# A change to a kernel

A Trainium2 kernel in raw Bass. Each change is traced through the code before it is run; then its result is given, and at the end why.

## The inputs

From the reference program:

~~~python
kernel_name = 'mk_conv_preact_d2_conv_nchw512_9ce20b'
~~~

The reference program's inputs, by name, type and shape:

~~~text
x: float32 [8, 512, 128, 128]
L0_conv_Wa: float32 [64, 64]
L0_conv_ba: float32 [64]
L0_conv_Wb: float32 [64, 64]
L0_conv_bb: float32 [64]
L0_conv_Wv: float32 [64, 64]
L0_conv_bv: float32 [64]
L1_conv_bias: float32 [512]
L1_conv_up_filter: float32 [12]
L1_conv_down_filter: float32 [12]
~~~

## The kernel

This version passes the check below. Parts that the changes do not touch are left out, as marked.

~~~python
import concourse.bass as bass
from concourse import mybir
from contextlib import ExitStack
B, C, H, W = 8, 512, 128, 128
P = 128
HEAD = 64
HPU = P // HEAD
UNITS = B * C // P
CPB = C // P
GROUP = C // 32
NG = P // GROUP
EPS = 1e-5
WB = 4
NBLK = W // WB
BS = WB * H
RING = 4
XCH = 4
IMG = 8
NBAT = P // IMG
YRING = 4
LAG = 2
HALF = IMG // 2
TAPS = 12
UP = 2 * H + 10
REM = UP - 2 * P
RR = IMG * REM
DA, DB = 64, 69
DB0 = H - DB
DR = 5
SLOPE, CLAMP = 0.2, 256.0
GAIN = 2.0 ** 0.5
UPGAIN = 4.0
BIG = 3.0e38
N_SMALL = 22
def attention_then_filters(nc, x, WaT, ba, WbT, bb_, WvT, bv, bias, fup, fdn, out):
    fp32, bf16, fp16 = mybir.dt.float32, mybir.dt.bfloat16, mybir.dt.float16
    ALU, ACT, AX = mybir.AluOpType, mybir.ActivationFunctionType, mybir.AxisListType
# ... lines 38 to 41 left out
    with ctx:
        def sb(name, shape, dt=fp32):
            return ctx.enter_context(nc.sbuf_tensor(name, shape, dt))
        def pb(name, shape, dt=fp32):
            return ctx.enter_context(nc.psum_tensor(name, shape, dt))
        def sem(name):
            return ctx.enter_context(nc.semaphore(name))
        xc = sb("xc", [P, H * W])
        xh = sb("xh", [P, P, W])
        xc_wh = xc[:, :].rearrange("c (h w) -> c w h", w=W)
        xh_wc = xh[:, :, :].rearrange("h c w -> h w c")
# ... lines 53 to 61 left out
        bv_col = sb("bv_col", [P, 1])
# ... lines 63 to 77 left out
        wbs = sb("wbs", [P, P])
        wvs = sb("wvs", [P, P])
        wvh = sb("wvh", [P, P], bf16)
        bvs = sb("bvs", [P, 1])
# ... lines 82 to 85 left out
        m0, nm0, r0, nmr0, v0, t0 = (sc[:, i:i + 1] for i in range(6))
# ... lines 87 to 98 left out
        pt_ = [sb(f"pt{i}", [P, BS]) for i in range(2)]
        xb_ = [sb(f"xb{i}", [P, WB, P], bf16) for i in range(2)]
        ev_ = pe_
        tmax = [sb(f"tmax{i}", [P, WB, HPU], bf16) for i in range(2)]
        tspr = [sb(f"tspr{i}", [P, WB, HPU, HEAD], bf16) for i in range(2)]
        rinv = sb("rinv", [P, WB, HPU])
        zs_ = [t[:, :].rearrange("p (w h m) -> p w h m", w=WB, h=HPU) for t in pt_]
        sth = sb("sth", [P, NG, 4, 6])
        mvh = sb("mvh", [P, NG, 2])
# ... lines 108 to 111 left out
        xn = sb("xn", [P, IMG, W])
# ... lines 113 to 115 left out
        yb = sb("yb", [P, YRING, 2, UP])
        yc = sb("yc", [P, 2, 2, REM, IMG])
        yr = sb("yr", [RR, 2, UP])
        yrb = sb("yrb", [RR, 2, REM, IMG])
        z1 = sb("z1", [P, 2, 2, 2, HALF, H], fp16)
        zr = sb("zr", [RR, 2, H], fp16)
        ps = pb("ps", [P, 8, 512])
        b_ps = [ps[:, i, :] for i in (0, 1, 6, 7)]
        pt_ps = [ps[:, i, :] for i in (2, 3)]
        m_ps = ps[:, 4, 0:P]
        tiny = ps[:, 5, :]
        v_ps = b_ps[0:2]
# ... lines 128 to 139 left out
        s_xc = [sem(f"xc_piece{i}_loaded") for i in range(XCH)]
        s_xh = [sem(f"xh_loaded_{i}") for i in range(2)]
# ... lines 142 to 146 left out
        s_sq0 = sem("norm0_sqrt_ready")
        s_w = sem("scaled_weights_ready")
        s_bvp = sem("value_bias_product")
        s_b = sem("b_scores_in_psum")
        s_nblk = sem("block_max_ready")
        s_nm = sem("running_max_ready")
        s_p = sem("exp_b_ready")
        s_al = sem("alpha_ready")
        s_pt = sem("exp_b_transposed")
        s_ptc = sem("exp_b_transposed_copied")
        s_m = sem("block_sum_in_psum")
# ... lines 158 to 160 left out
        s_xbt = sem("xbar_t_ready")
        s_gp = sem("g_in_psum")
        s_g = sem("g_ready")
        s_xb = sem("xc_bf16_ready")
        s_vt = sem("v_transposed_in_psum")
        s_t = sem("v_max_ready")
        s_ts = sem("v_max_spread")
        s_v = sem("v_in_psum")
        s_e = sem("exp_v_ready")
        s_zz = sem("z_in_psum")
        s_zn = sem("z_normalised")
        s_x1 = sem("x1_written")
        s_gn1 = sem("norm1_stats_ready")
        s_gn1p = sem("norm1_averaged")
# ... lines 175 to 184 left out
        s_yq = sem("remainder_columns_kept")
# ... lines 186 to 189 left out
        s_dz = sem("down_rows_in_psum")
# ... lines 191 to 200 left out
        ZCREDIT = 4
        s_alone = sem("lone_waits")
        ACREDIT = 3
        DCREDIT = 2
        OCREDIT = 3
        ONE = 1
        YCREDIT = 2
        block = ctx.enter_context(nc.Block())
        def wait_alone(eng, semaphore, value):
            eng.wait_ge(semaphore, value)
            eng.sem_inc(s_alone, 1)
        def steps(eng, n, unroll, step):
            for r in range(unroll):
                step(r, r, lambda b: r >= b, lambda a: True)
            with eng.Fori(1, n // unroll - 1) as k:
                for r in range(unroll):
                    step(unroll * k + r, r, lambda b: True, lambda a: True)
            for r in range(unroll):
                step(n - unroll + r, r, lambda b: True, lambda a: r + a < unroll)
        @block.sync
        def _(sp):
            def load_xc(u):
                n = H * W // XCH
                for i in range(XCH):
                    sp.dma_start(xc[:, i * n:(i + 1) * n], x_ch[u, :, i * n:(i + 1) * n]).then_inc(s_xc[i], 16)
            def load_xh(u, j, par):
                sp.dma_start(xh[:, bass.ts(j, IMG), :], x_row[u, :, bass.ts(j, IMG), :]).then_inc(s_xh[par], 16)
            load_xc(0)
            sp.dma_start(f_up[:, :], fup.rearrange("(a n) -> a n", a=1).to_broadcast([P, TAPS])).then_inc(s_par, 16)
            sp.dma_start(f_dn[:, :], fdn.rearrange("(a n) -> a n", a=1).to_broadcast([P, TAPS])).then_inc(s_par, 16)
            sp.dma_start(bias_b[:, :], bias.rearrange("(a n) -> a n", a=1).to_broadcast([P, C])).then_inc(s_par, 16)
            sp.dma_start(bv_row[:, :].rearrange("a (t n) -> a t n", t=HPU),
                         bv.rearrange("(a t n) -> a t n", a=1, t=1).to_broadcast([1, HPU, HEAD])).then_inc(s_par, 16)
            sp.wait_ge(s_wz, 1)
            for h in range(HPU):
                d = slice(h * HEAD, (h + 1) * HEAD)
                for dst, src in ((wa2, WaT), (wb2, WbT), (wv2, WvT)):
                    sp.dma_start(dst[d, d], src).then_inc(s_par, 16)
                sp.dma_start(ba_diag[d, d], ba.rearrange("(a n) -> a n", a=1).to_broadcast([HEAD, HEAD])).then_inc(s_par, 16)
                sp.dma_start(bb_col[d, :], bb_.rearrange("(n a) -> n a", a=1)).then_inc(s_par, 16)
                sp.dma_start(bv_col[d, :], bv.rearrange("(n a) -> n a", a=1)).then_inc(s_par, 16)
            for i in range(REM):
                sp.dma_start(bias_r[i * IMG:(i + 1) * IMG, :], bias.rearrange("(t n) -> n t", n=IMG),
                             allow_slow_non_contiguous=True).then_inc(s_par, 16)
            sp.wait_ge(s_cst, 1)
            for j in range(NBAT):
                load_xh(0, j, j % 2)
            def unit(u, more):
                if more:
                    wait_alone(sp, s_v, NBLK * (u + 1))
                    wait_alone(sp, s_xb, NBLK * (u + 1))
                    load_xc(u + 1)
                def batch(j, par, before, after):
                    wait_alone(sp, s_o, 2 * (NBAT * u + j + 1) + OCREDIT)
                    sp.dma_start(out_row[u, :, bass.ts(j, IMG), :], xh[:, bass.ts(j, IMG), :]).then_inc(s_st[par], 16)
                    if before(1):
                        wait_alone(sp, s_st[1 - par], 16 * (NBAT // 2 * u + (j - 1) // 2 + 1))
                        if more:
                            load_xh(u + 1, j - 1, 1 - par)
                steps(sp, NBAT, 2, batch)
                wait_alone(sp, s_st[1], 16 * (NBAT // 2 * (u + 1)))
                if more:
                    load_xh(u + 1, NBAT - 1, 1)
            with sp.Fori(0, UNITS - 1) as u:
                unit(u, True)
            unit(UNITS - 1, False)
        @block.gpsimd
        def _(pool):
            yflat = xh[:, 0:TAPS * UP // W + 1, :].rearrange("p a b -> p (a b)")
            tflat = yb[:, :, :, :].rearrange("p a b c -> p (a b c)")
            nc.gpsimd.memset(wa2[:], 0.0)
            nc.gpsimd.memset(wb2[:], 0.0)
            nc.gpsimd.memset(wv2[:], 0.0)
            nc.gpsimd.memset(ba_diag[:], 0.0).then_inc(s_wz, 1)
            nc.gpsimd.memset(yflat, 0.0)
            nc.gpsimd.memset(tflat, 0.0)
            nc.gpsimd.memset(ident[:], 0.0)
            nc.gpsimd.memset(nident[:], 0.0)
            nc.gpsimd.memset(avg_c[:], 1.0 / GROUP).then_inc(s_zero, 1)
            pool.wait_ge(s_zero, 1)
            nc.gpsimd.affine_select(out=yflat[:, 0:TAPS * UP].rearrange("p (k u) -> p k u", k=TAPS),
                                    in_=yflat[:, 0:TAPS * UP].rearrange("p (k u) -> p k u", k=TAPS),
                                    compare_op=ALU.not_equal, fill=1.0, base=0,
                                    pattern=[[1, TAPS], [-1, UP]], channel_multiplier=2)
            nc.gpsimd.affine_select(out=tflat[:, 0:TAPS * DB].rearrange("p (k u) -> p k u", k=TAPS),
                                    in_=tflat[:, 0:TAPS * DB].rearrange("p (k u) -> p k u", k=TAPS),
                                    compare_op=ALU.not_equal, fill=1.0, base=-1,
                                    pattern=[[1, TAPS], [-2, DB]], channel_multiplier=1)
            mr = tflat[0:RR, TAPS * DB:TAPS * (DB + IMG * DR)].rearrange("p (k i q) -> p k i q", k=TAPS, i=IMG)
            o = TAPS * (DB + IMG * DR)
            mo = tflat[0:RR, o:o + IMG * REM].rearrange("p (i q) -> p i q", i=IMG)
            nc.gpsimd.affine_select(out=mr, in_=mr, compare_op=ALU.not_equal, fill=1.0, base=-IMG,
                                    pattern=[[IMG, TAPS], [-1, IMG], [-2 * IMG, DR]], channel_multiplier=1)
            nc.gpsimd.affine_select(out=mo, in_=mo, compare_op=ALU.not_equal, fill=1.0, base=0,
                                    pattern=[[-1, IMG], [-IMG, REM]], channel_multiplier=1)
            nc.gpsimd.affine_select(out=ident[:], in_=ident[:], compare_op=ALU.not_equal, fill=1.0, base=0,
                                    pattern=[[-1, P]], channel_multiplier=1)
            nc.gpsimd.affine_select(out=nident[:], in_=nident[:], compare_op=ALU.not_equal, fill=-1.0, base=0,
                                    pattern=[[-1, P]], channel_multiplier=1).then_inc(s_zero, 1)
            pool.wait_ge(s_zero, 2)
            a3 = avg_c[:].rearrange("p (g c) -> p g c", c=GROUP)
            nc.gpsimd.affine_select(out=a3, in_=a3, compare_op=ALU.is_ge, fill=0.0, base=0,
                                    pattern=[[-GROUP, NG], [0, GROUP]], channel_multiplier=1).then_inc(s_zero, 1)
            pool.wait_ge(s_zero, 3)
            nc.gpsimd.affine_select(out=a3, in_=a3, compare_op=ALU.is_ge, fill=0.0, base=GROUP - 1,
                                    pattern=[[GROUP, NG], [0, GROUP]], channel_multiplier=-1).then_inc(s_mask, 1)
            def spread(k, par):
                wait_alone(pool, s_t, k + 1)
                nc.gpsimd.tensor_copy(tspr[par][:], tmax[par][:].unsqueeze(3).to_broadcast([P, WB, HPU, HEAD])).then_inc(s_ts, 1)
            pool.sem_inc(s_yq, YRING)
            def clip_rows(g, par):
                wait_alone(pool, s_t1, IMG * (g + 1))
                nc.gpsimd.tensor_copy(t1r[:, par, :, :, :], t1[:, par, :, :, 2 * P:UP].rearrange("p t i q -> p t q i")).then_inc(s_tq, 1)
                for i in range(IMG):
                    v = yb[:, i % YRING, :, :]
                    wait_alone(pool, s_lr, IMG * g + i + 1)
                    nc.gpsimd.tensor_scalar(v[:, :, 0:2 * P], v[:, :, 0:2 * P], CLAMP, -CLAMP, ALU.min,
                                            ALU.max).then_inc(s_yc, 1)
                    nc.gpsimd.tensor_scalar(yc[:, par, :, :, i], v[:, :, 2 * P:UP], CLAMP, -CLAMP, ALU.min,
                                            ALU.max).then_inc(s_yq, 1)
            with pool.Fori(0, UNITS) as u:
                with pool.Fori(0, NBLK // 2) as k:
                    spread(NBLK * u + 2 * k, 0)
                    spread(NBLK * u + 2 * k + 1, 1)
                with pool.Fori(0, NBAT // 2) as j:
                    clip_rows(NBAT * u + 2 * j, 0)
                    clip_rows(NBAT * u + 2 * j + 1, 1)
        @block.scalar
        def _(act):
            act.sem_inc(s_y, YCREDIT)
            act.sem_inc(s_al, ACREDIT)
            def unit(u):
                act.wait_ge(s_var0, u + 1)
                act.activation(t0, v0, ACT.Sqrt).then_inc(s_sq0, 1)
                def exp_b(k, r, before, after):
                    now, last = slice(r, r + 1), slice((r - 1) % RING, (r - 1) % RING + 1)
                    act.wait_ge(s_nm, NBLK * u + k + 1)
                    act.activation(alpha[:, now], nrun[:, last], ACT.Exp, scale=-1.0,
                                   bias=nrun[:, now]).then_inc(s_al, 1)
                    act.activation(pe_[r % 2][:, :], b_ps[r], ACT.Exp, bias=bexp[:, now],
                                   accum_out=sblk[:, now]).then_inc(s_p, 1)
                    if before(1):
                        act.wait_ge(s_pt, NBLK * u + k)
                        act.activation(pt_[1 - r % 2][:, :], pt_ps[1 - r % 2], ACT.Copy).then_inc(s_ptc, 1)
                steps(act, NBLK, RING, exp_b)
                act.wait_ge(s_pt, NBLK * (u + 1))
                act.activation(pt_[1][:, :], pt_ps[1], ACT.Copy).then_inc(s_ptc, 1)
                def to_bf16(k, par):
                    act.activation(xb_[par][:, :, :], xc_wh[:, bass.ts(k, WB), :], ACT.Identity,
                                   bias=nm0).then_inc(s_xb, 1)
                def exp_v(k, r, before, after):
                    par = r % 2
                    if after(2):
                        act.wait_ge(s_vt, NBLK * u + k + 1)
                        to_bf16(k + 2, par)
                    act.wait_ge(s_v, NBLK * u + k + 1)
                    act.activation(ev_[par][:, :], v_ps[par], ACT.Exp, bias=bvs[:, 0:1]).then_inc(s_e, 1)
                to_bf16(0, 0)
                to_bf16(1, 1)
                steps(act, NBLK, RING, exp_v)
                act.wait_ge(s_var1, u + 1)
                act.activation(v1[:, :], v1[:, :], ACT.Sqrt).then_inc(s_sq1, 1)
                def t1_high(g, i, par):
                    act.wait_ge(s_s1, IMG * g + i + 1)
                    act.activation(t1[:, par, 0, i, :], s1_ps[:, 0:UP], ACT.Copy).then_inc(s_th, 1)
                def xn_high(j, par, gr):
                    act.activation(xn_2[:, par, 0, :, :], xh[:, bass.ts(j, IMG), :], ACT.Identity,
                                   scale=r1[:, bass.ds(gr, 1)], bias=nmr1[:, bass.ds(gr, 1)]).then_inc(s_xnh, 1)
                def down_high(g, half):
                    for c in range(2):
                        act.wait_ge(s_dz, 4 * g + 2 * half + c + 1)
                        act.activation(z1[:, half, 0, c, :, :].rearrange("p a b -> p (a b)"), dz_ps[c],
                                       ACT.Copy).then_inc(s_zh, 1)
                def remainder_high(g):
                    act.wait_ge(s_zrp, g + 1 + ONE)
                    act.activation(zr[:, 0, :], o_ps[0:RR, 0:H], ACT.Copy).then_inc(s_zrh, 1)
                def batch(j, par, before, after):
                    g = NBAT * u + j
                    c0 = (u % CPB) * P + j * IMG
                    for i in range(IMG):
                        act.wait_ge(s_yp, IMG * g + i + 1)
                        act.wait_ge(s_yq, IMG * g + i + 1)
                        act.activation(yb[:, i % YRING, :, :], y_ps[i % 2], ACT.Identity, scale=UPGAIN * GAIN,
                                       bias=bias_b[:, bass.ds(c0 + i, 1)]).then_inc(s_y, 1)
                        if after(1):
                            t1_high(g + 1, i, 1 - par)
                        if i == 0:
                            act.wait_ge(s_yrp, g + 1)
                            act.activation(yr[:, par, :], o_ps[0:RR, 0:UP], ACT.Identity, scale=UPGAIN * GAIN,
                                           bias=bias_r[:, bass.ds((u % CPB) * NBAT + j, 1)]).then_inc(s_yr, 1)
                        if i == LAG - 1 and before(1):
                            down_high(g - 1, 1)
                            remainder_high(g - 1)
                        if i == LAG and after(2):
                            xn_high(j + 2, par, (j + 2) // 2)
                        if i == HALF - 1 + LAG:
                            down_high(g, 0)
# ... lines 398 to 409 left out
        def _(dve):
            def c_stats(k):
                return nc.vector.bn_stats(stc[:, bass.ds(k, 1), :].rearrange("p a b -> p (a b)"), xc[:, bass.ts(k, 512)])
            dve.sem_inc(s_zn, ZCREDIT)
            dve.sem_inc(s_z1, DCREDIT)
            dve.sem_inc(s_o, OCREDIT)
            for started in (s_ma, s_zr):
                dve.sem_inc(started, ONE)
            n_par = 4 + 6 * HPU + REM
            dve.wait_ge(s_par, 16 * n_par)
# ... lines 420 to 463 left out
            def unit(u, more):
                n = [0]
                def link(ins):
                    ins.then_inc(s_small, 1)
                    n[0] += 1
                    wait_alone(dve, s_small, N_SMALL * u + n[0])
# ... lines 470 to 486 left out
                nc.vector.memset(nrun[:, RING - 1:RING], BIG)
                nc.vector.memset(mrun[:], 0.0).then_inc(s_w, 1)
                dve.wait_ge(s_bvp, u + 1)
                link(nc.vector.tensor_tensor(bvs[:], tiny[:, 4:5], bv_col[:], ALU.add))
                link(nc.vector.tensor_tensor(bbs[:], tiny[:, 5:6], bb_col[:], ALU.add))
                def add_block(bb, r):
                    now = slice(r % RING, r % RING + 1)
                    dve.wait_ge(s_m, bb + 1)
                    dve.wait_ge(s_al, bb + 1 + ACREDIT)
                    dve.wait_ge(s_ma, bb + ONE)
                    nc.vector.scalar_tensor_tensor(srun[:], srun[:], alpha[:, now], sblk[:, now], ALU.mult, ALU.add)
                    nc.vector.scalar_tensor_tensor(mrun[:], mrun[:], alpha[:, now], m_ps,
                                                   ALU.mult, ALU.add).then_inc(s_ma, 1)
                def max_b(k, r, before, after):
                    bb = NBLK * u + k
                    now, last = slice(r, r + 1), slice((r - 1) % RING, (r - 1) % RING + 1)
                    dve.wait_ge(s_b, bb + 1)
                    nc.vector.tensor_reduce(nblk[:, r % 2:r % 2 + 1], b_ps[r], AX.X, ALU.max,
                                            negate=True).then_inc(s_nblk, 1)
                    dve.wait_ge(s_nblk, 2 * bb + 1)
                    dve.wait_ge(s_al, bb - 2 + ACREDIT)
                    nc.vector.scalar_tensor_tensor(nrun[:, now], nblk[:, r % 2:r % 2 + 1], bbs[:, 0:1],
                                                   nrun[:, last], ALU.subtract, ALU.min).then_inc(s_nblk, 1)
                    dve.wait_ge(s_nblk, 2 * bb + 2)
                    nc.vector.tensor_tensor(bexp[:, now], nrun[:, now], bbs[:], ALU.add).then_inc(s_nm, 1)
                    if before(3):
                        add_block(bb - 3, r - 3)
                steps(dve, NBLK, RING, max_b)
                for k in range(NBLK - 3, NBLK):
                    add_block(NBLK * u + k, k)
                wait_alone(dve, s_ma, NBLK * (u + 1) + ONE)
                link(nc.vector.reciprocal(rsum[:], srun[:]))
                nc.vector.tensor_scalar(xbar[:], mrun[:], rsum[:], None, ALU.mult).then_inc(s_xbar, 1)
                dve.wait_ge(s_xbp, u + 1)
                for h in range(HPU):
                    d = slice(h * HEAD, (h + 1) * HEAD)
                    last = nc.vector.tensor_scalar(xbart[d, d], tiny[d, d], r0[d, :], nmr0[d, :], ALU.mult, ALU.add)
                last.then_inc(s_xbt, 1)
                dve.wait_ge(s_gp, u + 1)
                nc.vector.tensor_tensor(gaug[:, :, 0:HEAD], tiny[:, P:2 * P].rearrange("p (h m) -> p h m", h=HPU),
                                        ba_diag[:].rearrange("p (h m) -> p h m", h=HPU), ALU.add).then_inc(s_g, 1)
                def add_z(k, par):
                    bb = NBLK * u + k
                    dve.wait_ge(s_zz, bb + 1)
                    nc.vector.reciprocal(rinv[:].rearrange("p w h -> p (w h)"),
                                         z_ps[par][:, :, HEAD:HPU * (HEAD + 1):HEAD + 1]).then_inc(s_zn, 1)
                    dve.wait_ge(s_zn, 2 * bb + 1 + ZCREDIT)
                    zv = z_ps[par][:, :, 0:HPU * (HEAD + 1)].rearrange("p w (h m) -> p w h m", h=HPU)[:, :, :, 0:HEAD]
                    nc.vector.tensor_tensor(zs_[par][:], zv, rinv[:].unsqueeze(3).to_broadcast([P, WB, HPU, HEAD]),
                                            ALU.mult).then_inc(s_zn, 1)
                    dve.wait_ge(s_zn, 2 * bb + 2 + ZCREDIT)
                    xv = xh_wc[:, bass.ts(k, WB), :]
                    nc.vector.tensor_tensor(xv, xv, zs_[par][:].rearrange("p w h m -> p w (h m)"),
                                            ALU.add).then_inc(s_x1, 1)
                def max_v(k, r, before, after):
                    par = r % 2
                    dve.wait_ge(s_vt, NBLK * u + k + 1)
                    nc.vector.tensor_reduce(tmax[par][:].rearrange("p w h -> p (w h)"),
                                            vt_ps[par].rearrange("p (a n) -> p a n", n=HEAD), AX.X,
                                            ALU.max).then_inc(s_t, 1)
                    if before(2):
                        add_z(k - 2, par)
                steps(dve, NBLK, RING, max_v)
                add_z(NBLK - 2, 0)
                add_z(NBLK - 1, 1)
                wait_alone(dve, s_x1, NBLK * (u + 1))
                for gr in range(NG):
                    for q in range(4):
                        c = gr * GROUP + q * 4
# ... lines 556 to 560 left out
                link(nc.vector.tensor_tensor(v1[:], mvh[:, :, 0], mvh[:, :, 0], ALU.mult))
                nc.vector.tensor_tensor(mvh[:, :, 1], mvh[:, :, 1], v1[:], ALU.add).then_inc(s_gn1, 1)
                dve.wait_ge(s_gn1p, u + 1)
                t2 = tiny[:, 0:2 * NG].rearrange("p (g t) -> p g t", t=2)
# ... lines 565 to 571 left out
                def norm(j, gr):
                    nc.vector.tensor_scalar(xn[:], xh[:, bass.ts(j, IMG), :], m1[:, bass.ds(gr, 1)],
                                            r1[:, bass.ds(gr, 1)], ALU.subtract, ALU.mult).then_inc(s_xs, 1)
                def norm_low(j, par):
                    dve.wait_ge(s_xnh, NBAT * u + j + 1)
                    dve.wait_ge(s_xs, NBAT * u + j + 1)
                    nc.vector.tensor_tensor(xn_2[:, par, 1, :, :], xn[:], xn_2[:, par, 0, :, :],
                                            ALU.subtract).then_inc(s_xn, 1)
                def t1_low(g, i, par):
                    dve.wait_ge(s_th, IMG * g + i + 1)
                    nc.vector.tensor_tensor(t1[:, par, 1, i, :], s1_ps[:, 0:UP], t1[:, par, 0, i, :],
                                            ALU.subtract).then_inc(s_t1, 1)
                def down_low(g, half, c):
                    dve.wait_ge(s_zh, 4 * g + 2 * half + c + 1)
                    lo, hi = (z1[:, half, i, c, :, :].rearrange("p a b -> p (a b)") for i in (1, 0))
                    nc.vector.tensor_tensor(lo, dz_ps[c], hi, ALU.subtract).then_inc(s_z1, 1)
                def remainder_low(g):
                    dve.wait_ge(s_zrh, g + 1)
                    nc.vector.tensor_tensor(zr[:, 1, :], o_ps[0:RR, 0:H], zr[:, 0, :], ALU.subtract).then_inc(s_zr, 1)
                def add_out(g, j, half):
                    dve.wait_ge(s_op, 2 * g + half + 1)
                    v = xh[:, bass.ds(j * IMG + half * HALF, HALF), :].rearrange("p c w -> p (c w)")
                    nc.vector.tensor_tensor(v, o_ps, v, ALU.add).then_inc(s_o, 1)
# ... lines 595 to 601 left out
                def remainder_rows(g, par):
                    dve.wait_ge(s_yr, g + 1)
                    v = yr[:, par, :]
                    nc.vector.scalar_tensor_tensor(v, v, SLOPE, v, ALU.mult, ALU.max).then_inc(s_yrc, 1)
                    dve.wait_ge(s_yrc, 3 * g + 1)
                    nc.vector.tensor_scalar(v, v, CLAMP, -CLAMP, ALU.min, ALU.max).then_inc(s_yrc, 1)
                    dve.wait_ge(s_yrc, 3 * g + 2)
                    nc.vector.tensor_tensor(yrb[:, par, :, :], v[:, 2 * P:UP].unsqueeze(2).to_broadcast([RR, REM, IMG]),
                                            own[:].unsqueeze(1).to_broadcast([RR, REM, IMG]), ALU.mult).then_inc(s_yrc, 1)
                def batch(j, par, before, after):
                    g = NBAT * u + j
                    for i in range(IMG):
                        v = yb[:, i % YRING, :, :]
                        dve.wait_ge(s_y, IMG * g + i + 1 + YCREDIT)
                        nc.vector.scalar_tensor_tensor(v, v, SLOPE, v, ALU.mult, ALU.max).then_inc(s_lr, 1)
                        if after(1):
                            t1_low(g + 1, i, 1 - par)
                        if i == 0:
                            remainder_rows(g, par)
                        if i == LAG - 1 and before(1):
                            for c in range(2):
                                down_low(g - 1, 1, c)
                            remainder_low(g - 1)
                        if i == HALF - 1 + LAG:
                            for c in range(2):
                                down_low(g, 0, c)
                        if before(1) and i in (4, 6):
                            add_out(g - 1, j - 1, i // 6)
                        if more and i in (4, 7):
                            c_stats(2 * j + i // 7)
                        if after(2) and i == 2:
                            norm(j + 2, (j + 2) // 2)
                        if after(2) and i == 3:
                            norm_low(j + 2, par)
# ... lines 636 to 649 left out
        def _(pe):
            def mm(o, l, r, start, stop=True, share=False):
                return nc.tensor.matmul(o, l, r, start=start, stop=stop, skip_group_check=share)
            def mm3(o, lh, ll, rh, rl, first):
                mm(o, lh, rh, first, True, share=True)
                mm(o, lh, rl, False, True, share=True)
                return mm(o, ll, rh, False, True, share=True)
            pe.sem_inc(s_zrp, ONE)
            def unit(u):
                pe.wait_ge(s_gn0, u + 1)
                pe.wait_ge(s_z1, 4 * NBAT * u + DCREDIT)
                mm(tiny[:, 0:2], avg_c[:], mvc[:], True).then_inc(s_gn0p, 1)
                pe.wait_ge(s_w, u + 1)
                mm(tiny[:, 5:6], wbs[:], nm0, True)
                mm(tiny[:, 4:5], wvs[:], nm0, True).then_inc(s_bvp, 1)
                def proj_b(k, r):
                    mm(b_ps[r % RING], wbs[:], xc_wh[:, bass.ts(k, WB), :], True).then_inc(s_b, 1)
                def sum_block(k, par):
                    bb = NBLK * u + k
                    pe.wait_ge(s_ptc, bb + 1)
                    pe.wait_ge(s_ma, bb + ONE)
                    for w in range(WB):
                        last = mm(m_ps, pt_[par][:, w * H:(w + 1) * H], xh_wc[:, WB * k + w, :], w == 0, w == WB - 1)
                    last.then_inc(s_m, 1)
                def attend(k, r, before, after):
                    par = r % 2
                    if after(2):
                        proj_b(k + 2, r + 2)
                    if before(2):
                        sum_block(k - 2, par)
                    pe.wait_ge(s_p, NBLK * u + k + 1)
                    for w in range(WB):
                        last = nc.tensor.transpose(pt_ps[par][:, w * H:(w + 1) * H], pe_[par][:, w * H:(w + 1) * H],
                                                   ident[:])
                    last.then_inc(s_pt, 1)
                pe.wait_ge(s_y, IMG * NBAT * u + YCREDIT)
                proj_b(0, 0)
                proj_b(1, 1)
                for i in range(2):
                    pe.wait_ge(s_xh[i], 16 * NBAT // 2 * (u + 1))
                steps(pe, NBLK, RING, attend)
                for k in (NBLK - 2, NBLK - 1):
                    sum_block(k, k % 2)
                pe.wait_ge(s_xbar, u + 1)
                nc.tensor.transpose(tiny[:, 0:P], xbar[:], ident[:]).then_inc(s_xbp, 1)
                pe.wait_ge(s_xbt, u + 1)
                mm(tiny[:, P:2 * P], xbart[:], wa2[:], True).then_inc(s_gp, 1)
                def v_t(k, par):
                    pe.wait_ge(s_xb, NBLK * u + k + 1)
                    mm(vt_ps[par], ones_row[:], bv_row4[:].rearrange("a w n -> a (w n)"), True)
                    for w in range(WB):
                        last = mm(vt_ps[par][:, w * P:(w + 1) * P], xb_[par][:, w, :], wvh[:], False, True,
                                  share=True)
                    last.then_inc(s_vt, 1)
                def z(k, par):
                    pe.wait_ge(s_e, NBLK * u + k + 1)
                    pe.wait_ge(s_zn, 2 * (NBLK * u + k - 2) + 2 + ZCREDIT)
                    for w in range(WB):
                        last = mm(z_ps[par][:, w, 0:HPU * (HEAD + 1)], ev_[par][:, w * H:(w + 1) * H],
                                  gaug[:].rearrange("p h m -> p (h m)"), True)
                    last.then_inc(s_zz, 1)
                def values(k, r, before, after):
                    par = r % 2
                    mm(v_ps[par], wvs[:], xc_wh[:, bass.ts(k, WB), :], True)
                    if before(1):
                        z(k - 1, 1 - par)
                    pe.wait_ge(s_ts, NBLK * u + k + 1)
                    for w in range(WB):
                        last = mm(v_ps[par][:, w * H:(w + 1) * H],
                                  tspr[par][:, w, :, :].rearrange("p h m -> p (h m)"), nident[:], False,
                                  True, share=True)
                    last.then_inc(s_v, 1)
                    if after(2):
                        v_t(k + 2, par)
# ... lines 724 to 730 left out
                def up_rows(g, i, par):
                    if i == 0:
                        pe.wait_ge(s_xn, g + 1)
                    else:
                        pe.wait_ge(s_t1, IMG * g + i)
                    mm3(s1_ps[:, 0:UP], xn_2[:, par, 0, i, :], xn_2[:, par, 1, i, :], up_2[:, 0, :], up_2[:, 1, :],
                        True).then_inc(s_s1, 1)
                def up_columns(g, i, par):
                    pe.wait_ge(s_y, IMG * g + i - 1 + YCREDIT)
                    for c in range(2):
                        v = slice(c * P, (c + 1) * P)
                        last = mm3(y_ps[i % 2][:, c, :], t1[:, par, 0, i, v], t1[:, par, 1, i, v], up_2[:, 0, :],
                                   up_2[:, 1, :], True)
                    last.then_inc(s_yp, 1)
                def down(o, la, lb, first):
                    mm(o[:, 0:DA], la, dn_t[:, DB - DA:DB], first, True, share=True)
                    return mm(o[:, DB0:H], lb, dn_t[:], False, True, share=True)
# ... lines 748 to 761 left out
                def down_columns(g, half):
                    pe.wait_ge(s_z1, 4 * g + 2 * half + 2 + DCREDIT)
                    pe.wait_ge(s_zr, g + 1 + ONE)
                    pe.wait_ge(s_o, 2 * g + half + OCREDIT)
                    for r in range(HALF):
                        o = o_ps[:, r * W:(r + 1) * W]
                        a, b = ([z1[:, half, i, c, r, :] for i in range(2)] for c in range(2))
                        mm3(o[:, 0:DA], *a, dn_2[:, 0, DB - DA:DB], dn_2[:, 1, DB - DA:DB], r == 0)
                        mm3(o[:, DB0:H], *b, dn_2[:, 0, :], dn_2[:, 1, :], False)
                    o = o_ps.rearrange("p (r w) -> p r w", w=W)[:, :, W - DR:W]
                    q = slice(half * HALF, (half + 1) * HALF)
                    mm3(o, zr[:, 0, :], zr[:, 1, :], dr_2[:, 0, q, :], dr_2[:, 1, q, :], False).then_inc(s_op, 1)
                def remainder_rows(g, par):
                    pe.wait_ge(s_tq, g + 1)
                    high, low = (t1r[:, par, i, :, :].rearrange("p q i -> p (q i)") for i in range(2))
                    mm3(o_ps[0:RR, 0:UP], high, low, up_2[:, 0, :], up_2[:, 1, :], True).then_inc(s_yrp, 1)
                def remainder_columns(g, par):
                    pe.wait_ge(s_yq, IMG * (g + 1) + YRING)
                    down(o_ps[0:RR, :], yc[:, par, 0, :, :].rearrange("p q i -> p (q i)"),
                         yc[:, par, 1, :, :].rearrange("p q i -> p (q i)"), True)
                    mm(o_ps[0:RR, H - DR:H], yrb[:, par, :, :].rearrange("p q i -> p (q i)"), dn_rs[:], False, True,
                       share=True).then_inc(s_zrp, 1)
                def batch(j, par, before, after):
                    g = NBAT * u + j
                    for i in range(IMG):
                        up_columns(g, i, par)
                        if after(1):
                            if i == 0:
                                pe.wait_ge(s_t1, IMG * (g + 1))
                            up_rows(g + 1, i, 1 - par)
                        if i >= LAG:
                            down_rows(g, i - LAG, par)
                        elif before(1):
                            down_rows(g - 1, IMG + i - LAG, 1 - par)
                        if i == 0:
                            pe.wait_ge(s_o, 2 * (g - 1 if before(1) else g) + OCREDIT)
                            remainder_rows(g, par)
                        if before(1):
                            if i == LAG - 1:
                                pe.wait_ge(s_yr, g + 1)
                                remainder_columns(g - 1, 1 - par)
                            if i in (3, 5):
                                down_columns(g - 1, i // 4)
# ... lines 805 to 817 left out
def kernel(x, L0_conv_Wa, L0_conv_ba, L0_conv_Wb, L0_conv_bb, L0_conv_Wv, L0_conv_bv, L1_conv_bias, L1_conv_up_filter,
# ... lines 819 to 827 left out
    for name, a in host.items():
        a = np.ascontiguousarray(a)
        arrays["in_" + name] = a
        args.append(nc.dram_tensor("in_" + name, a.shape, mybir.dt.from_np(a.dtype), kind="ExternalInput").ap())
    o = nc.dram_tensor("out_0", (B, C, H, W), mybir.dt.float32, kind="ExternalOutput").ap()
# ... lines 833 to 836 left out
~~~

## The check

Each version is built for the chip and then run in the instruction-level simulator with its race detector on. The run must end, and the outputs must be finite and agree with the reference within bounds. A version can fail by a data race, a semaphore race, a deadlock, NaN or inf, wrong values, a read of memory that it has not written, or a refusal by the build. The simulator fills memory that was never written with NaN and refuses most reads of bytes that still belong to an earlier tile.

## Change 1, to the kernel above

~~~diff
--- before.py
+++ after.py
@@ -31,7 +31,7 @@
 GAIN = 2.0 ** 0.5
 UPGAIN = 4.0
 BIG = 3.0e38
-N_SMALL = 22
+N_SMALL = 21
 def attention_then_filters(nc, x, WaT, ba, WbT, bb_, WvT, bv, bias, fup, fdn, out):
     fp32, bf16, fp16 = mybir.dt.float32, mybir.dt.bfloat16, mybir.dt.float16
     ALU, ACT, AX = mybir.AluOpType, mybir.ActivationFunctionType, mybir.AxisListType
@@ -119,6 +119,8 @@
         yrb = sb("yrb", [RR, 2, REM, IMG])
         z1 = sb("z1", [P, 2, 2, 2, HALF, H], fp16)
         zr = sb("zr", [RR, 2, H], fp16)
+        xcb = [yb[:, i, :, :].rearrange("p c u -> p (c u)")[:, 0:BS] for i in range(YRING)]
+        xhb = [xn[:, i * WB:(i + 1) * WB, :] for i in range(2)]
         ps = pb("ps", [P, 8, 512])
         b_ps = [ps[:, i, :] for i in (0, 1, 6, 7)]
         pt_ps = [ps[:, i, :] for i in (2, 3)]
@@ -147,6 +149,8 @@
         s_sq0 = sem("norm0_sqrt_ready")
         s_w = sem("scaled_weights_ready")
         s_bvp = sem("value_bias_product")
+        s_xcb = sem("xc_block_gathered")
+        s_xhb = sem("xh_block_gathered")
         s_b = sem("b_scores_in_psum")
         s_nblk = sem("block_max_ready")
         s_nm = sem("running_max_ready")
@@ -161,6 +165,7 @@
         s_xbt = sem("xbar_t_ready")
         s_gp = sem("g_in_psum")
         s_g = sem("g_ready")
+        s_xv = sem("xc_block_centred")
         s_xb = sem("xc_bf16_ready")
         s_vt = sem("v_transposed_in_psum")
         s_t = sem("v_max_ready")
@@ -168,7 +173,8 @@
         s_v = sem("v_in_psum")
         s_e = sem("exp_v_ready")
         s_zz = sem("z_in_psum")
-        s_zn = sem("z_normalised")
+        s_zn = sem("z_sums_inverted")
+        s_zs = sem("z_normalised")
         s_x1 = sem("x1_written")
         s_gn1 = sem("norm1_stats_ready")
         s_gn1p = sem("norm1_averaged")
@@ -205,6 +211,8 @@
         OCREDIT = 3
         ONE = 1
         YCREDIT = 2
+        MCREDIT = 2
+        XCREDIT = 2
         block = ctx.enter_context(nc.Block())
         def wait_alone(eng, semaphore, value):
             eng.wait_ge(semaphore, value)
@@ -247,8 +255,7 @@
                 load_xh(0, j, j % 2)
             def unit(u, more):
                 if more:
-                    wait_alone(sp, s_v, NBLK * (u + 1))
-                    wait_alone(sp, s_xb, NBLK * (u + 1))
+                    wait_alone(sp, s_xv, NBLK * (u + 1))
                     load_xc(u + 1)
                 def batch(j, par, before, after):
                     wait_alone(sp, s_o, 2 * (NBAT * u + j + 1) + OCREDIT)
@@ -304,9 +311,17 @@
             pool.wait_ge(s_zero, 3)
             nc.gpsimd.affine_select(out=a3, in_=a3, compare_op=ALU.is_ge, fill=0.0, base=GROUP - 1,
                                     pattern=[[GROUP, NG], [0, GROUP]], channel_multiplier=-1).then_inc(s_mask, 1)
-            def spread(k, par):
-                wait_alone(pool, s_t, k + 1)
+            def gather_h(u, k, par):
+                wait_alone(pool, s_m, NBLK * u + k + 1)
+                nc.gpsimd.tensor_copy(xhb[par], xh_wc[:, bass.ts(k, WB), :]).then_inc(s_xhb, 1)
+            def spread(u, k, par):
+                wait_alone(pool, s_t, NBLK * u + k + 1)
                 nc.gpsimd.tensor_copy(tspr[par][:], tmax[par][:].unsqueeze(3).to_broadcast([P, WB, HPU, HEAD])).then_inc(s_ts, 1)
+            def add_z(u, k, par):
+                wait_alone(pool, s_zs, NBLK * u + k + 1)
+                xv = xh_wc[:, bass.ts(k, WB), :]
+                nc.gpsimd.tensor_tensor(xv, xv, zs_[par][:].rearrange("p w h m -> p w (h m)"), ALU.add).then_inc(s_x1, 1)
+            pool.sem_inc(s_x1, XCREDIT)
             pool.sem_inc(s_yq, YRING)
             def clip_rows(g, par):
                 wait_alone(pool, s_t1, IMG * (g + 1))
@@ -319,9 +334,19 @@
                     nc.gpsimd.tensor_scalar(yc[:, par, :, :, i], v[:, :, 2 * P:UP], CLAMP, -CLAMP, ALU.min,
                                             ALU.max).then_inc(s_yq, 1)
             with pool.Fori(0, UNITS) as u:
+                for i in range(2):
+                    wait_alone(pool, s_xh[i], 16 * NBAT // 2 * (u + 1))
                 with pool.Fori(0, NBLK // 2) as k:
-                    spread(NBLK * u + 2 * k, 0)
-                    spread(NBLK * u + 2 * k + 1, 1)
+                    gather_h(u, 2 * k, 0)
+                    gather_h(u, 2 * k + 1, 1)
+                for par in range(2):
+                    spread(u, par, par)
+                with pool.Fori(1, NBLK // 2) as k:
+                    for par in range(2):
+                        spread(u, 2 * k + par, par)
+                        add_z(u, 2 * k + par - 2, par)
+                for par in range(2):
+                    add_z(u, NBLK - 2 + par, par)
                 with pool.Fori(0, NBAT // 2) as j:
                     clip_rows(NBAT * u + 2 * j, 0)
                     clip_rows(NBAT * u + 2 * j + 1, 1)
@@ -330,6 +355,15 @@
             act.sem_inc(s_y, YCREDIT)
             act.sem_inc(s_al, ACREDIT)
             def unit(u):
+                def gather_c(k, r):
+                    act.activation(xcb[r].rearrange("p (w h) -> p w h", w=WB), xc_wh[:, bass.ts(k, WB), :],
+                                   ACT.Copy).then_inc(s_xcb, 1)
+                for q in range(XCH):
+                    act.wait_ge(s_xc[q], 16 * (u + 1))
+                act.wait_ge(s_dz, 4 * NBAT * u + ONE)
+                act.wait_ge(s_yq, IMG * NBAT * u + YRING)
+                for k in range(RING):
+                    gather_c(k, k)
                 act.wait_ge(s_var0, u + 1)
                 act.activation(t0, v0, ACT.Sqrt).then_inc(s_sq0, 1)
                 def exp_b(k, r, before, after):
@@ -339,24 +373,20 @@
                                    bias=nrun[:, now]).then_inc(s_al, 1)
                     act.activation(pe_[r % 2][:, :], b_ps[r], ACT.Exp, bias=bexp[:, now],
                                    accum_out=sblk[:, now]).then_inc(s_p, 1)
-                    if before(1):
-                        act.wait_ge(s_pt, NBLK * u + k)
-                        act.activation(pt_[1 - r % 2][:, :], pt_ps[1 - r % 2], ACT.Copy).then_inc(s_ptc, 1)
+                    if after(RING):
+                        gather_c(k + RING, r)
                 steps(act, NBLK, RING, exp_b)
-                act.wait_ge(s_pt, NBLK * (u + 1))
-                act.activation(pt_[1][:, :], pt_ps[1], ACT.Copy).then_inc(s_ptc, 1)
-                def to_bf16(k, par):
-                    act.activation(xb_[par][:, :, :], xc_wh[:, bass.ts(k, WB), :], ACT.Identity,
-                                   bias=nm0).then_inc(s_xb, 1)
+                def centre(k, r):
+                    act.activation(xcb[r].rearrange("p (w h) -> p w h", w=WB), xc_wh[:, bass.ts(k, WB), :], ACT.Identity,
+                                   bias=nm0).then_inc(s_xv, 1)
                 def exp_v(k, r, before, after):
                     par = r % 2
-                    if after(2):
-                        act.wait_ge(s_vt, NBLK * u + k + 1)
-                        to_bf16(k + 2, par)
+                    if after(3):
+                        centre(k + 3, (r + 3) % RING)
                     act.wait_ge(s_v, NBLK * u + k + 1)
-                    act.activation(ev_[par][:, :], v_ps[par], ACT.Exp, bias=bvs[:, 0:1]).then_inc(s_e, 1)
-                to_bf16(0, 0)
-                to_bf16(1, 1)
+                    act.activation(ev_[par][:, :], v_ps[par], ACT.Exp, bias=bv_col[:, 0:1]).then_inc(s_e, 1)
+                for k in range(3):
+                    centre(k, k)
                 steps(act, NBLK, RING, exp_v)
                 act.wait_ge(s_var1, u + 1)
                 act.activation(v1[:, :], v1[:, :], ACT.Sqrt).then_inc(s_sq1, 1)
@@ -368,7 +398,7 @@
                                    scale=r1[:, bass.ds(gr, 1)], bias=nmr1[:, bass.ds(gr, 1)]).then_inc(s_xnh, 1)
                 def down_high(g, half):
                     for c in range(2):
-                        act.wait_ge(s_dz, 4 * g + 2 * half + c + 1)
+                        act.wait_ge(s_dz, 4 * g + 2 * half + c + 1 + ONE)
                         act.activation(z1[:, half, 0, c, :, :].rearrange("p a b -> p (a b)"), dz_ps[c],
                                        ACT.Copy).then_inc(s_zh, 1)
                 def remainder_high(g):
@@ -410,7 +440,6 @@
         def _(dve):
             def c_stats(k):
                 return nc.vector.bn_stats(stc[:, bass.ds(k, 1), :].rearrange("p a b -> p (a b)"), xc[:, bass.ts(k, 512)])
-            dve.sem_inc(s_zn, ZCREDIT)
             dve.sem_inc(s_z1, DCREDIT)
             dve.sem_inc(s_o, OCREDIT)
             for started in (s_ma, s_zr):
@@ -487,16 +516,18 @@
                 nc.vector.memset(nrun[:, RING - 1:RING], BIG)
                 nc.vector.memset(mrun[:], 0.0).then_inc(s_w, 1)
                 dve.wait_ge(s_bvp, u + 1)
-                link(nc.vector.tensor_tensor(bvs[:], tiny[:, 4:5], bv_col[:], ALU.add))
                 link(nc.vector.tensor_tensor(bbs[:], tiny[:, 5:6], bb_col[:], ALU.add))
                 def add_block(bb, r):
                     now = slice(r % RING, r % RING + 1)
-                    dve.wait_ge(s_m, bb + 1)
+                    dve.wait_ge(s_m, bb + 1 + MCREDIT)
                     dve.wait_ge(s_al, bb + 1 + ACREDIT)
                     dve.wait_ge(s_ma, bb + ONE)
                     nc.vector.scalar_tensor_tensor(srun[:], srun[:], alpha[:, now], sblk[:, now], ALU.mult, ALU.add)
                     nc.vector.scalar_tensor_tensor(mrun[:], mrun[:], alpha[:, now], m_ps,
                                                    ALU.mult, ALU.add).then_inc(s_ma, 1)
+                def copy_t(k, par):
+                    dve.wait_ge(s_pt, NBLK * u + k + 1)
+                    nc.vector.tensor_copy(pt_[par][:, :], pt_ps[par]).then_inc(s_ptc, 1)
                 def max_b(k, r, before, after):
                     bb = NBLK * u + k
                     now, last = slice(r, r + 1), slice((r - 1) % RING, (r - 1) % RING + 1)
@@ -509,9 +540,12 @@
                                                    nrun[:, last], ALU.subtract, ALU.min).then_inc(s_nblk, 1)
                     dve.wait_ge(s_nblk, 2 * bb + 2)
                     nc.vector.tensor_tensor(bexp[:, now], nrun[:, now], bbs[:], ALU.add).then_inc(s_nm, 1)
+                    if before(1):
+                        copy_t(k - 1, (r - 1) % 2)
                     if before(3):
                         add_block(bb - 3, r - 3)
                 steps(dve, NBLK, RING, max_b)
+                copy_t(NBLK - 1, 1)
                 for k in range(NBLK - 3, NBLK):
                     add_block(NBLK * u + k, k)
                 wait_alone(dve, s_ma, NBLK * (u + 1) + ONE)
@@ -525,31 +559,35 @@
                 dve.wait_ge(s_gp, u + 1)
                 nc.vector.tensor_tensor(gaug[:, :, 0:HEAD], tiny[:, P:2 * P].rearrange("p (h m) -> p h m", h=HPU),
                                         ba_diag[:].rearrange("p (h m) -> p h m", h=HPU), ALU.add).then_inc(s_g, 1)
-                def add_z(k, par):
+                def norm_z(k, par):
                     bb = NBLK * u + k
                     dve.wait_ge(s_zz, bb + 1)
                     nc.vector.reciprocal(rinv[:].rearrange("p w h -> p (w h)"),
                                          z_ps[par][:, :, HEAD:HPU * (HEAD + 1):HEAD + 1]).then_inc(s_zn, 1)
-                    dve.wait_ge(s_zn, 2 * bb + 1 + ZCREDIT)
+                    dve.wait_ge(s_zn, bb + 1)
+                    dve.wait_ge(s_x1, bb + 1)
                     zv = z_ps[par][:, :, 0:HPU * (HEAD + 1)].rearrange("p w (h m) -> p w h m", h=HPU)[:, :, :, 0:HEAD]
                     nc.vector.tensor_tensor(zs_[par][:], zv, rinv[:].unsqueeze(3).to_broadcast([P, WB, HPU, HEAD]),
-                                            ALU.mult).then_inc(s_zn, 1)
-                    dve.wait_ge(s_zn, 2 * bb + 2 + ZCREDIT)
-                    xv = xh_wc[:, bass.ts(k, WB), :]
-                    nc.vector.tensor_tensor(xv, xv, zs_[par][:].rearrange("p w h m -> p w (h m)"),
-                                            ALU.add).then_inc(s_x1, 1)
+                                            ALU.mult).then_inc(s_zs, 1)
+                def cast(k, par, r):
+                    dve.wait_ge(s_xv, NBLK * u + k + 1)
+                    nc.vector.tensor_copy(xb_[par][:].rearrange("p w h -> p (w h)"), xcb[r]).then_inc(s_xb, 1)
                 def max_v(k, r, before, after):
                     par = r % 2
                     dve.wait_ge(s_vt, NBLK * u + k + 1)
                     nc.vector.tensor_reduce(tmax[par][:].rearrange("p w h -> p (w h)"),
                                             vt_ps[par].rearrange("p (a n) -> p a n", n=HEAD), AX.X,
                                             ALU.max).then_inc(s_t, 1)
+                    if after(2):
+                        cast(k + 2, par, (r + 2) % RING)
                     if before(2):
-                        add_z(k - 2, par)
+                        norm_z(k - 2, par)
+                cast(0, 0, 0)
+                cast(1, 1, 1)
                 steps(dve, NBLK, RING, max_v)
-                add_z(NBLK - 2, 0)
-                add_z(NBLK - 1, 1)
-                wait_alone(dve, s_x1, NBLK * (u + 1))
+                norm_z(NBLK - 2, 0)
+                norm_z(NBLK - 1, 1)
+                wait_alone(dve, s_x1, NBLK * (u + 1) + XCREDIT)
                 for gr in range(NG):
                     for q in range(4):
                         c = gr * GROUP + q * 4
@@ -655,21 +693,24 @@
                 mm(o, lh, rl, False, True, share=True)
                 return mm(o, ll, rh, False, True, share=True)
             pe.sem_inc(s_zrp, ONE)
+            pe.sem_inc(s_dz, ONE)
+            pe.sem_inc(s_m, MCREDIT)
             def unit(u):
                 pe.wait_ge(s_gn0, u + 1)
                 pe.wait_ge(s_z1, 4 * NBAT * u + DCREDIT)
                 mm(tiny[:, 0:2], avg_c[:], mvc[:], True).then_inc(s_gn0p, 1)
                 pe.wait_ge(s_w, u + 1)
-                mm(tiny[:, 5:6], wbs[:], nm0, True)
-                mm(tiny[:, 4:5], wvs[:], nm0, True).then_inc(s_bvp, 1)
+                mm(tiny[:, 5:6], wbs[:], nm0, True).then_inc(s_bvp, 1)
                 def proj_b(k, r):
-                    mm(b_ps[r % RING], wbs[:], xc_wh[:, bass.ts(k, WB), :], True).then_inc(s_b, 1)
+                    pe.wait_ge(s_xcb, NBLK * u + k + 1)
+                    mm(b_ps[r % RING], wbs[:], xcb[r % RING], True).then_inc(s_b, 1)
                 def sum_block(k, par):
                     bb = NBLK * u + k
                     pe.wait_ge(s_ptc, bb + 1)
                     pe.wait_ge(s_ma, bb + ONE)
+                    pe.wait_ge(s_xhb, bb + 1)
                     for w in range(WB):
-                        last = mm(m_ps, pt_[par][:, w * H:(w + 1) * H], xh_wc[:, WB * k + w, :], w == 0, w == WB - 1)
+                        last = mm(m_ps, pt_[par][:, w * H:(w + 1) * H], xhb[par][:, w, :], w == 0, w == WB - 1)
                     last.then_inc(s_m, 1)
                 def attend(k, r, before, after):
                     par = r % 2
@@ -685,8 +726,6 @@
                 pe.wait_ge(s_y, IMG * NBAT * u + YCREDIT)
                 proj_b(0, 0)
                 proj_b(1, 1)
-                for i in range(2):
-                    pe.wait_ge(s_xh[i], 16 * NBAT // 2 * (u + 1))
                 steps(pe, NBLK, RING, attend)
                 for k in (NBLK - 2, NBLK - 1):
                     sum_block(k, k % 2)
@@ -703,14 +742,14 @@
                     last.then_inc(s_vt, 1)
                 def z(k, par):
                     pe.wait_ge(s_e, NBLK * u + k + 1)
-                    pe.wait_ge(s_zn, 2 * (NBLK * u + k - 2) + 2 + ZCREDIT)
+                    pe.wait_ge(s_zs, NBLK * u + k - 2 + 1 + ZCREDIT)
                     for w in range(WB):
                         last = mm(z_ps[par][:, w, 0:HPU * (HEAD + 1)], ev_[par][:, w * H:(w + 1) * H],
                                   gaug[:].rearrange("p h m -> p (h m)"), True)
                     last.then_inc(s_zz, 1)
                 def values(k, r, before, after):
                     par = r % 2
-                    mm(v_ps[par], wvs[:], xc_wh[:, bass.ts(k, WB), :], True)
+                    mm(v_ps[par], wvs[:], xcb[r], True)
                     if before(1):
                         z(k - 1, 1 - par)
                     pe.wait_ge(s_ts, NBLK * u + k + 1)
~~~

### Trace

1. The hunks, in order.
- `N_SMALL` 22 to 21: the target of `s_small`.
- `xcb`: four 512-column views on `yb`. `xhb`: two views on `xn`.
- New semaphores `s_xcb`, `s_xhb`, `s_xv`, `s_zs`; `s_zn` renamed in role. New `MCREDIT`, `XCREDIT`, both 2.
- sync: one wait on `s_xv` before `load_xc`.
- gpsimd: `gather_h`, `spread(u, k, par)`, `add_z` (from vector), a credit on `s_x1`, waits on `s_xh`.
- scalar: `gather_c`, `centre`; `pt_` copies and `to_bf16` removed; exp bias `bv_col`; `s_dz` offset by `ONE`.
- vector: `sem_inc(s_zn, ZCREDIT)` removed; `bvs` link removed; `copy_t`, `norm_z`, `cast` added; `s_m` and `s_x1` offsets.
- tensor: credits on `s_dz`, `s_m`; `proj_b` and `values` read `xcb`, `sum_block` reads `xhb`; `z` waits on `s_zs`.

2. Link count. `link(nc.vector.tensor_tensor(bvs[:], ...))` goes, so each unit makes one increment of `s_small` fewer, and 22 - 1 = 21. The count agrees.

3. Views. A `yb` slot holds 2 * UP = 2 * 266 = 532 contiguous floats, of which 512 are taken. `xhb[1]` covers rows 4 to 7 of `xn`'s 8. In bounds, fp32, in SBUF: legal for scalar and gpsimd to write and for tensor to read. `add_z` on gpsimd touches `xh` and `zs_`, both SBUF. `copy_t` reads `pt_ps` on vector, which may read PSUM. No illegal operand appears.

4. `xcb` in the first phase. `gather_c(k + RING, r)` writes slot r in `exp_b(k)`, after `act.wait_ge(s_nm, NBLK * u + k + 1)`. That implies `s_b` at k + 1, so `proj_b(k)` has read the slot. For k = 0, gather 4 refills slot 0 after projection 0. The last gather is k = 31, from `exp_b(27)`. The tensor side waits `s_xcb` at k + 1. Ordered both ways.

5. `yb` at unit 0. Is the mask data in `tflat` still needed when `gather_c(0, 0)` writes slot 0? The scalar engine waits for `s_xc`, `s_dz` at 1 and `s_yq` at 4. The last comes from `pool.sem_inc(s_yq, YRING)`, after the pool has waited `s_zero` at 3, so the affine selects that fill `tflat` are complete. The readers of `tflat` are in left-out vector lines, and the scalar engine's outer loop is left out too. Whether a wait covers this is not printed; it is a possible race, left open and not a basis for the verdict.

6. `xhb` and `s_m`. With credit 2, `gather_h(u, 0, 0)` waits `s_m` at 1 and `gather_h(u, 1, 1)` at 2: both pass. `gather_h` for k = 2 waits 3, meaning `sum_block(0)` is done with `xhb[0]`. At k = 31 it waits 32, meaning sum 29 is done. `sum_block` waits `s_xhb` at bb + 1, and `add_block` waits `s_m` at bb + 1 + 2. Consistent.

7. `copy_t`. `max_b(k)` issues `copy_t(k - 1, ...)`, which waits `s_pt` at k. Transposes k - 1 need `s_p` at k, from `exp_b(k - 1)`, which needs `s_nm` at k, already given by `max_b(k - 1)`. Tensor's `sum_block(k - 3)` ahead of those transposes needs `s_ma` through block k - 4, done in `max_b(k - 1)`. No cycle. Transposes k overwrite `pt_ps[par]` after `sum_block(k - 2)` has waited `s_ptc` at k - 1. The closing copy is `copy_t(NBLK - 1, 1)`, giving 32 copies.

8. `centre` and `cast`. `centre(k + 3, ...)` rewrites the slot of block k - 1; `exp_v(k - 1)` has already waited `s_v` at k, so the value matmul k - 1 is complete, and `s_v` descends from `s_vt`, which needed `s_xb` from cast k - 1. For k = 1, slot 0 is rewritten after `s_v` at 1. `values(k)` reads `xcb[r]` after `v_t(k)` had waited `s_xb`, itself after `s_xv`. Centring before the product replaces the bias product: the weights times (x - mean) plus `bv_col` equals the old `bvs` form. Reads of `xc` by `centre` end with `s_xv` at 32, which sync awaits.

9. `s_x1`. `norm_z(0)` waits 1 and `norm_z(1)` waits 2, both met by the credit. `norm_z(2)` waits 3, after `add_z(0)` has read `zs_[0]`. Vector's closing wait is 32 + 2, every add of the unit. Sound, once `norm_z` is reached.

10. `s_zs`. Who raises it? The only incrementer is `norm_z`: `ALU.mult).then_inc(s_zs, 1)`. The semaphore is created by this diff, so an untouched left-out line cannot raise it under that name. The other credits are all added in the diff: `pe.sem_inc(s_dz, ONE)`, `pe.sem_inc(s_m, MCREDIT)`, `pool.sem_inc(s_x1, XCREDIT)`. For `s_zs` there is none; the removed `dve.sem_inc(s_zn, ZCREDIT)` has no successor.

11. `z` by hand at u = 0. The wait is `pe.wait_ge(s_zs, NBLK * u + k - 2 + 1 + ZCREDIT)` with `ZCREDIT = 4`.
- k = 0: 0 - 2 + 1 + 4 = 3.
- k = 1: 4. k = 2: 5.
- k = 31: 34, above even the 32 that a whole unit yields.
Before the change the wait at k = 0 was 2 * (-2) + 2 + 4 = 2 against a credit of 4, and passed.
Does anything bring `s_zs` to 3 before `z(0)`? `norm_z(0)` begins with `dve.wait_ge(s_zz, bb + 1)`, that is 1, and `s_zz` is raised only by `last.then_inc(s_zz, 1)` at the end of `z(0)`. So `z(0)` waits for three normalisations, and the first normalisation waits for `z(0)`.

12. The stop, engine by engine. Tensor issues `values(0)` in full, then the first matmul of `values(1)`, then `z(0, 0)`: `s_e` reaches 1, `s_zs` stays 0. Scalar finishes `exp_v(0)` and waits in `exp_v(1)` for `s_v` at 2. Vector does `max_v(0)` and `max_v(1)`, casts 2 and 3; `max_v(2)` can run, since `v_t(2)` was issued in `values(0)`, and then `norm_z(0)` waits for `s_zz`. The pool passes the two leading spreads and `spread(u, 2, 0)`, then waits in `add_z(u, 0, 0)` for `s_zs` at 1. Sync waits for `s_xv` at 32. Nobody can move, whatever the timing.

13. Remaining places. `down_high` waits `s_dz` with `+ ONE`, matching the credit. is unaffected; the body of `down_rows` is left out, so its own waits are not judged.

14. Weighing. The cycle between `z(0)` and `norm_z(0)` in unit 0 is certain on every schedule. The overwriting of `tflat` by the first gathers is only possible and hangs on unprinted lines; if real, it would be met earlier as a data race. The forecast is that the run stops in the value phase of the first unit, a deadlock through the missing credit on `s_zs`.

Verdict before the run: it deadlocks (chance of passing: 2 in 100).

### Result

The version deadlocked.

~~~text
DeadlockException: Deadlock detected!
simulate(): machine quiescent with 48 timeline(s) still parked — deadlock:
  core 0 I-110: parked on SemWait { wait: SyncWait { sync_type: semaphore, id: 137, ant_name: Some("xc_block_centred"), wait_mode: sem_ge_reg, wait_value: None, wait_reg: Some("SP_tmp_107") }, receive_overhead_ns: 0 }
  core 0 I-2473: parked on SemWait { wait: SyncWait { sync_type: semaphore, id: 144, ant_name: Some("z_in_psum"), wait_mode: sem_ge_reg, wait_value: None, wait_reg: Some("DVE_tmp_2124") }, receive_overhead_ns: 7 }
  core 0 I-4873: parked on SemWait { wait: SyncWait { sync_type: semaphore, id: 146, ant_name: Some("z_normalised"), wait_mode: sem_ge_reg, wait_value: None, wait_reg: Some("PE_tmp_4602") }, receive_overhead_ns: 29 }
~~~

## Trying a fix

Steps 10 to 12 found it: I-4873 is `z` parked on `z_normalised` (id 146), I-2473 is `norm_z` parked on `z_in_psum` (id 144). The repair must supply `s_zs` with `ZCREDIT`, and offset the other printed wait, in the pool's `add_z`, equally.

~~~diff
--- before.py
+++ after.py
@@ -319,5 +319,5 @@
                 nc.gpsimd.tensor_copy(tspr[par][:], tmax[par][:].unsqueeze(3).to_broadcast([P, WB, HPU, HEAD])).then_inc(s_ts, 1)
             def add_z(u, k, par):
-                wait_alone(pool, s_zs, NBLK * u + k + 1)
+                wait_alone(pool, s_zs, NBLK * u + k + 1 + ZCREDIT)
                 xv = xh_wc[:, bass.ts(k, WB), :]
                 nc.gpsimd.tensor_tensor(xv, xv, zs_[par][:].rearrange("p w h m -> p w (h m)"), ALU.add).then_inc(s_x1, 1)
@@ -441,4 +441,5 @@
             def c_stats(k):
                 return nc.vector.bn_stats(stc[:, bass.ds(k, 1), :].rearrange("p a b -> p (a b)"), xc[:, bass.ts(k, 512)])
+            dve.sem_inc(s_zs, ZCREDIT)
             dve.sem_inc(s_z1, DCREDIT)
             dve.sem_inc(s_o, OCREDIT)
~~~

With credit 4, `z(0)` and `z(1)` pass at 3 and 4, and `z(2)` waits 5, so `norm_z(0)` has read its bank. `add_z(0)` waits 5 and cannot read `zs_` early. The new risk is code not reached before: `rinv` has one buffer, and the next reciprocal no longer waits for the multiply, though both run in order on vector. The later phases look ordered, so a pass is likelier than not. Chance of passing: 77 in 100.

The patched version failed with a data race.

~~~text
RaceCondition: Single-core race (core 0)
WRITE(rinv) without proper synchronization with prior op READ(rinv) which is DVE instruction #316, but this WRITE is only synchronized with DVE instructions through #315.
Prior Instruction I-2477 : DVE TensorTensor wait:S[x1_written]>=R[DVE_tmp_2125] out=[dt.float32@pt0_set:[[512, 128], [1, 512]]] in=[dt.float32@ps_set+1024:[[4096, 128], [256, 4], [65, 2], [1, 64]], dt.float32@rinv_set:[[8, 128], [1, 8], [0, 64]]] op=AluOpType.mult  update:S[z_normalised]++1
Current Instruction I-2485 : DVE Reciprocal wait:S[z_in_psum]>=R[DVE_tmp_2140] out=[dt.float32@rinv_set:[[8, 128], [1, 8]]] in=[dt.float32@ps_set+2112:[[4096, 128], [256, 4], [65, 2]]]  update:S[z_sums_inverted]++1
~~~

### A second try, on top of the first

The run shows that the first fault is gone: `z(0)` passed, and a second fault that it hid now shows. The prior instruction, I-2477, is the multiply of `norm_z`, reading `rinv` as DVE instruction #316; I-2485 is the next block's reciprocal, overwriting the one `rinv` buffer while synchronized only through #315. The old `add_z` waited for its own multiply, at `2 * bb + 2 + ZCREDIT`, before the add on the same engine. The change moved that add to the pool and dropped the wait. In `norm_z`, `s_zz` and `s_x1` count other work, and `s_zn` counts reciprocals only. The reciprocal must wait for the previous multiply: `s_zs` at `bb + ZCREDIT`. A second buffer alone would leave reuse unproved.

~~~diff
--- before.py
+++ after.py
@@ -564,4 +564,5 @@
                     bb = NBLK * u + k
                     dve.wait_ge(s_zz, bb + 1)
+                    dve.wait_ge(s_zs, bb + ZCREDIT)
                     nc.vector.reciprocal(rinv[:].rearrange("p w h -> p (w h)"),
                                          z_ps[par][:, :, HEAD:HPU * (HEAD + 1):HEAD + 1]).then_inc(s_zn, 1)
~~~

At block 0 the wait is 4, met by the credit; at block 1 it is 5, met by the first multiply, which stands earlier on vector. So `rinv` is rewritten only after its last reader, and no cycle arises. `zs_`, `xb_`, `tspr` and `xhb` are rewritten after waits that reach their readers. The risk left lies in the filter phase and later units, where some waits are not printed. Chance of passing: 82 in 100.

The patched version passed the check.

The run confirms the credit and the `rinv` wait together; no run tested the `add_z` hunk alone, and the patched version was not run on a chip. The patch removes both reported faults. No run shows whether a chip, whose vector queue is in order, would meet the `rinv` race.

"A second buffer alone would leave reuse unproved" is false: `z(k + 2)` waits for multiply k through `s_zs`, and reciprocal k + 2 waits for `z(k + 2)` through `s_zz`, so two buffers would do.

## Why change 1 failed

A wait whose target includes a credit needs that credit on the semaphore it names. `dve.sem_inc(s_zn, ZCREDIT)` supplied it before the change.

A rewrite of a buffer must be ordered after the buffer's last reader, directly or through a chain. For `rinv`, the old wait on the second `s_zn` count gave that order.

A chip would hang at the missing credit too: the Trainium skill's "Debugging Trainium Hangs" lists unsatisfiable semaphore waits as a cause.

The trace in hindsight. The real cause was reached: step 10 found the missing credit, and step 11's count of 3 against 0 recounts correctly.

Step 9 holds for `s_x1`, which covers `zs_`. No step checked the reuse of the single `rinv`; the first try's run reported that reuse as a race, which the deadlock had hidden. The first try's forecast named this risk and left it unmended.

Step 5 rested on left-out lines. The gathers into `yb` are unchanged in the patched version, so its possible `tflat` race is settled for the simulator only. Step 13 left `down_rows` unjudged; it passed too.

To carry over. When a change moves a credited wait to another semaphore, as by splitting one in two, evaluate each wait at its first trip against the initial credit of the name it now uses, and add the same credit to every other wait on that name. Then check which buffer reuse the removed waits had ordered, here `rinv`, even between two instructions of one engine.
